# A change to a kernel

A Trainium2 kernel in raw Bass. Each change is traced through the code before it is run; then its result is given, and at the end why.

## The inputs

From the reference program:

~~~python
kernel_name = 'mk_adaln_ffn_d1_seqx_r8_1f7107'
~~~

The reference program's inputs, by name, type and shape:

~~~text
x: float32 [32, 32, 256]
itok_B_1_198: int32 [32]
L0_cond_weights: float32 [200, 32, 32]
L0_ffn_gate_w: float32 [256, 8]
L0_ffn_w1: float32 [8, 256, 1024]
L0_ffn_b1: float32 [8, 1024]
L0_ffn_w2: float32 [8, 1024, 256]
L0_ffn_b2: float32 [8, 256]
L0_ffn_wd: float32 [8, 256, 32]
L0_ffn_wu: float32 [8, 32, 256]
L0_ffn_sw1: float32 [256, 1024]
L0_ffn_sb1: float32 [1024]
L0_ffn_sw2: float32 [1024, 256]
L0_ffn_sb2: float32 [256]
L0_ffn_swd: float32 [256, 32]
L0_ffn_swu: float32 [32, 256]
~~~

## The kernel

This version passes the check below. Parts that the changes do not touch are left out, as marked.

~~~python
from contextlib import ExitStack
import concourse.bass as bass
from concourse import mybir
F32 = mybir.dt.float32
F32R = mybir.dt.float32r
BF16 = mybir.dt.bfloat16
I32 = mybir.dt.int32
U32 = mybir.dt.uint32
ALU = mybir.AluOpType
ACT = mybir.ActivationFunctionType
AX_X = mybir.AxisListType.X
P = 128
B, C, D = 32, 32, 256
T = B * C
NT = T // P
SPT = P // C
E, K = 8, 2
H = 4 * D
RANK = 32
CAP = int(T * 1.25 / E)
SLOTS = K * CAP
SHARED_SCALE = 0.2
KD = D // P
NF = H // P
HT = NF + 1
HALF = T // 2
HTILES = HALF // P
QUARTER = HALF // 2
QTILES = QUARTER // P
EARLY = HTILES + QTILES
LAST = E + 2
ROW = D + 4
VALUES = 5
ST = (SLOTS + P - 1) // P
ST_ROWS = [min(P, SLOTS - s * P) for s in range(ST)]
LEAST = K * T // E
TILES = [ST] * (E - 1) + [LEAST // P]
SCATTERS = sum(TILES)
CHUNKS = 4
LATE_LO = 1
FC = H // CHUNKS
# ... lines 42 to 50 stand in the diff
WARM_UP = 4
# ... lines 52 to 57 stand in the diff
N_BIAS = N_BIAS1 + N_SBIAS1
LOW = 3 * RANK
LOW_GATE = LOW + 2 * E
def build(nc, x, itok, cond_w, gate_w, w1, b1, w2, b2, wd, wu, sw1, sb1, sw2, sb2, swd, swu, out, slot_rows, cond_rows):
    with ExitStack() as ctx:
        def sb(name, shape, dt=F32):
            return ctx.enter_context(nc.sbuf_tensor(name, shape, dt))
        def bank(name):
            return ctx.enter_context(nc.psum_tensor(name, [P, 512], F32))
        def sem(name):
            return ctx.enter_context(nc.semaphore(name))
        hid_ps = [bank(f"hid_ps{i}") for i in range(3)]
        y_ps = [bank(f"y_ps{i}") for i in range(2)]
        turn_ps = [bank(f"turn_ps{i}") for i in range(2)]
        row_ps = bank("row_ps")
        ident = sb("ident", [P, P])
        before = sb("before", [P, P], BF16)
# ... lines 75 to 122 left out
        bias_rows = sb("bias_rows", [P, P])
        bias_t = sb("bias_t", [P, N_BIAS])
        less_high = sb("less_high", [P, 1])
        empty_row = sb("empty_row", [P, D])
# ... lines 127 to 133 stand in the diff
        xct_l = sb("xct_l", [P, KD, T], F32R)
        slot_in = [sb(f"slot_in{i}", [P, ST, D]) for i in range(2)]
        xs_h = sb("xs_h", [P, KD, SLOTS], F32R)
        xs_l = sb("xs_l", [P, KD, SLOTS], F32R)
        key_values = [sb(f"key_values{k}", [P, NT, VALUES, E * ST], BF16) for k in range(K)]
        low_gate_h, low_gate_l = [x[:, :, 0:LOW_GATE] for x in (xs_h, xs_l)]
# ... lines 140 to 142 left out
        y_row = sb("y_row", [P, ST, D])
        w1_raw = sb("w1_raw", [P, KD, H])
        wd_raw = sb("wd_raw", [P, KD, RANK])
        w2_raw = sb("w2_raw", [P, NF, D])
        wu_raw = sb("wu_raw", [P, D])
        w1_h = [sb(f"w1_h{i}", [P, KD, H], F32R) for i in range(2)]
        w1_l = [sb(f"w1_l{i}", [P, KD, H], F32R) for i in range(2)]
        wd_h = [sb(f"wd_h{i}", [P, KD, 3, RANK], F32R) for i in range(2)]
        wd_l = [sb(f"wd_l{i}", [P, KD, 3, RANK], F32R) for i in range(2)]
        w2_h = [sb(f"w2_h{i}", [P, NF, D], F32R) for i in range(2)]
# ... lines 153 to 160 stand in the diff
        low_s = sb("low_s", [P, HALF], F32R)
        low_last = xct_h[:, 0, 0:QUARTER]
        itok_in = sem("itok_in")
        x_loaded = [sem(f"x_loaded{h}") for h in range(2)]
# ... lines 165 to 170 left out
        cond_in = sem("cond_in")
        w1b_in = sem("w1b_in")
        slots_in = [sem(f"slots_in{i}") for i in range(2)]
        x_rows_out = [sem(f"x_rows_out{h}") for h in range(2)]
        spare_out = sem("spare_out")
        base_out = sem("base_out")
        combined = sem("combined")
# ... lines 178 to 195 stand in the diff
        gate_hi = sem("gate_hi")
        gate_lo = sem("gate_lo")
        logits_made = sem("logits_made")
        scores_copied = sem("scores_copied")
        bias_turned = sem("bias_turned")
        bias_ready = sem("bias_ready")
# ... lines 202 to 224 left out
        hid_made = sem("hid_made")
        hid_gelu = sem("hid_gelu")
# ... lines 227 to 240 left out
        slots_sided = sem("slots_sided")
        x_v = x.rearrange("b c f -> (b c) f").rearrange("(t p) f -> p t f", p=P)
        out_v = out[0:T, :].rearrange("(t p) f -> p t f", p=P)
# ... lines 244 to 267 stand in the diff
            if v > 0:
                return wd_h[par][:, :, :, :], wd_l[par][:, :, :, :]
            return [w[:, :, 0:LOW].rearrange("p k (g r) -> p k g r", g=3) for w in (low_gate_h, low_gate_l)]
        def made_count(u, j):
            if u == 1 and j == 0:
                return 2
            return hid_count(u, j) + (1 if u == 0 and j > 0 else 0)
        def hid_banks(u):
            if u == 0:
                six = [hid_ps[2], y_ps[1], y_ps[0], hid_ps[0], hid_ps[1], turn_ps[1]]
                return six + six[:HT - len(six)]
            if u == 1:
                return [row_ps] + [hid_ps[j % 3] for j in range(1, HT)]
            return turn_ps + hid_ps + turn_ps[:1] + hid_ps
        def hid_bank(u, j):
            return hid_banks(u)[j]
# ... lines 284 to 290 stand in the diff
        TURNED_AT = 2
        def y_before(v):
            return EARLY + sum(KD if e < ROWS_FROM else TILES[e] for e in range(v - 2))
        block = ctx.enter_context(nc.Block())
        @block.sync
        def _(sp):
            at_rank = {}
            def load_first(v):
                if v == 1:
                    sp.wait_ge(order_known, 1)
                if v <= E:
                    e = at_rank[v] = sp.value_load(order[0:1, v - 1:v], min_val=0, max_val=E - 1)
                if v <= E:
                    sp.wait_ge(wd_lo, v)
                    sp.dma_start(wd_raw[:, :, :], wd_v[e]).then_inc(wd_in, 16)
                sp.wait_ge(wu_lo, v)
                for g in range(3):
                    sp.dma_start(wu_raw[g * RANK:(g + 1) * RANK, :], wu[e] if v <= E else swu).then_inc(wu_in, 16)
                sp.dma_start(wu_raw[LOW:LOW + 2, :],
                             (b2[e] if v <= E else sb2).partition_broadcast(2)).then_inc(wu_in, 16)
                sp.wait_ge(w1_lo, v * CHUNKS)
                sp.dma_start(w1_raw[:, :, :], w1_v[e] if v <= E else sw1_v).then_inc(w1_in, 16)
            def load_second(v):
                sp.wait_ge(w2_lo, v * CHUNKS)
                sp.dma_start(w2_raw[:, :, :], w2_v[at_rank[v]] if v <= E else sw2_v).then_inc(w2_in, 16)
            sp.dma_start(itok_col[:, :], itok.rearrange("(b a) -> b a", a=1)).then_inc(itok_in, 16)
# ... lines 317 to 323 stand in the diff
            sp.dma_start(w2_raw[:, :, :], sw2_v).then_inc(w2_in, 16)
            for g in range(3):
                sp.dma_start(wu_raw[g * RANK:(g + 1) * RANK, :], swu).then_inc(wu_in, 16)
# ... lines 327 to 335 stand in the diff
            sp.dma_start(spare_v, empty_row[0:64, :].unsqueeze(1).to_broadcast([64, SLOTS // 64, D])).then_inc(spare_out, 16)
            sp.wait_ge(x_loaded[1], 16)
            sp.dma_start(out_v[:, EARLY:NT, :], x_in[:, EARLY:NT, :]).then_inc(base_out, 16)
            sp.wait_ge(base_done, HTILES)
            sp.dma_start(out_v[:, 0:HTILES, :], base[:, 0:HTILES, :]).then_inc(base_out, 16)
            load_first(2)
            load_second(2)
            sp.wait_ge(base_done, EARLY)
            sp.dma_start(out_v[:, HTILES:EARLY, :], base[:, HTILES:EARLY, :]).then_inc(base_out, 16)
# ... lines 345 to 347 left out
            sp.wait_ge(spare_out, 16)
            sp.wait_ge(combined, 16 * SCATTERS)
            sp.dma_start(base[:, EARLY:NT, :], out_v[:, EARLY:NT, :]).then_inc(sums_back, 16)
            for t in range(EARLY, NT):
                cols = slice(0, D if t < NT - 1 else P)
                sp.wait_ge(base_done, t + 1)
                sp.dma_start(out_v[:, t, cols], base[:, t, cols]).then_inc(base_out, 16)
            sp.wait_ge(base_out, 16 * (4 + QTILES))
        @block.gpsimd
        def _(pool):
            pool.memset(ident[:, :], 0.0).then_inc(ident_made, 1)
# ... lines 359 to 363 left out
            pool.indirect_dma_start(
                out=cond_g[:, :], out_offset=None, in_=cond_v,
                in_offset=bass.IndirectOffsetOnAxis(ap=itok_col[:, 0:1].bitcast(U32), axis=0)).then_inc(cond_in, 16)
# ... lines 367 to 388 left out
            def wd_hi_part(v, par):
                if v >= 2:
                    pool.wait_ge(hid_made, hid_before(v))
# ... lines 392 to 399 left out
            def gather(e, par):
                if e >= 2:
                    pool.wait_ge(slots_turned, (e - 1) * KD)
                for s in range(TILES[e]):
                    n = ST_ROWS[s]
                    pool.indirect_dma_start(
                        out=slot_in[par][0:n, s, :], out_offset=None, in_=x_rows,
                        in_offset=bass.IndirectOffsetOnAxis(ap=slot_src[0:n, e, s:s + 1].bitcast(U32),
                                                            axis=0)).then_inc(slots_in[par], 16)
            def combine(e, par):
# ... lines 410 to 412 left out
                for i, s in enumerate(rows_tiles(e) if e >= ROWS_FROM else range(ST)):
# ... lines 414 to 416 left out
                    pool.indirect_dma_start(
                        out=out, out_offset=bass.IndirectOffsetOnAxis(ap=slot_tok[0:n, e, s:s + 1].bitcast(U32), axis=0),
                        in_=y_row[0:n, s, :], in_offset=None,
# ... lines 420 to 431 stand in the diff
                                 w2_raw[:, c * FT:(c + 1) * FT, :]).then_inc(w2_hi, 1)
            wu_hi_part(0, 0)
            ranks = [0]
            def rank(ins):
                ranks[0] += 1
                ins.then_inc(ranking, 1)
                pool.wait_ge(ranking, ranks[0])
            def rank_experts():
# ... lines 440 to 443 left out
                rank(pool.tensor_tensor(tie[:, :], tie[:, :], col_of[:, 0, :], ALU.subtract))
                rank(pool.tensor_tensor(is_more[:, :, :], tie[:, :].unsqueeze(1).to_broadcast([P, E, E]),
                                        tie[:, :].unsqueeze(2).to_broadcast([P, E, E]), ALU.subtract))
# ... lines 447 to 450 left out
                rank(pool.tensor_tensor(has_rank[:, :, :], rank_at[:, :].unsqueeze(1).to_broadcast([P, E, E]),
                                        row_of[:, :, :], ALU.subtract))
# ... lines 453 to 458 left out
                for i, s in enumerate(STEPS_AT):
                    ins = pool.tensor_scalar(steps_down[:, i, :], rank_at[:, :], float(s), float(STEP), ALU.is_ge, ALU.mult)
                ins.then_inc(rank_ready, 1)
            rank_experts()
            wd_hi_part(1, 1)
# ... lines 464 to 470 stand in the diff
            def period(e, par):
                if e + 2 < E:
                    gather(e + 2, par)
# ... lines 474 to 484 left out
        @block.scalar
        def _(act):
            act.dma_start(bias_rows[0:N_BIAS1, :], b1.rearrange("e (t p) -> (e t) p", p=P)).then_inc(biases_in, 16)
            act.dma_start(bias_rows[N_BIAS1:N_BIAS1 + N_SBIAS1, :],
                          sb1.rearrange("(t p) -> t p", p=P)).then_inc(biases_in, 16)
            def w1_chunk(v, par, c):
                if c == 0:
                    act.wait_ge(w1_in, 16 * (v + 1))
                act.activation(w1_h[par][:, :, c * FC:(c + 1) * FC], w1_raw[:, :, c * FC:(c + 1) * FC],
                               ACT.Copy).then_inc(w1_hi, 1)
            def w2_chunk(v, par, c):
# ... lines 496 to 499 left out
                act.activation(w2_h[par][:, c * FT:(c + 1) * FT, :], w2_raw[:, c * FT:(c + 1) * FT, :],
                               ACT.Copy).then_inc(w2_hi, 1)
            act.wait_ge(warm_set, 1)
# ... lines 503 to 534 stand in the diff
                    act.wait_ge(y_made, HTILES)
                if u == 0 and j < 3:
                    pass
                else:
                    act.wait_ge(hid_split, hid_count(u, j) - 3)
                src = hid_bank(u, j)
                if j == 0:
                    act.activation(gelu_f[2 * RANK:3 * RANK, 0, 0:n], src[2 * RANK:3 * RANK, 0:n], ACT.Gelu)
                    act.activation(low_s[0:LOW, 0:n], src[0:LOW, 0:n], ACT.Gelu).then_inc(hid_gelu, 1)
                else:
                    act.activation(gelu_f[:, j % 3, 0:n], src[:, 0:n], ACT.Gelu, bias=bias(j - 1))
                    act.activation(hid_h[:, j - 1, 0:n], src[:, 0:n], ACT.Gelu, bias=bias(j - 1)).then_inc(hid_gelu, 1)
            def slots_hi_part():
                for k in range(KD):
                    act.activation(xs_h[:, k, :], turn_ps[k][:, 0:SLOTS], ACT.Copy).then_inc(slots_hi, 1)
            shared_bias = lambda f: bias_t[:, N_BIAS1 + f:N_BIAS1 + f + 1]
# ... lines 551 to 571 stand in the diff
                gelu_tile(1, j, QUARTER, shared_bias)
            for c in range(CHUNKS):
                w1_chunk(1, 1, c)
            for c in range(CHUNKS):
# ... lines 576 to 579 left out
            def period(e, par):
# ... lines 581 to 583 left out
                for c in range(CHUNKS):
                    w1_chunk(e + 2, par, c)
# ... lines 586 to 588 left out
                for c in range(CHUNKS):
                    w2_chunk(e + 2, par, c)
                for m in range(KD if e < ROWS_FROM else 0):
                    act.wait_ge(y_made, y_before(e + 2) + (m + 1))
                    act.activation(y_t[:, m, :], y_ps[m][:, 0:SLOTS], ACT.Copy).then_inc(y_copied, 1)
# ... lines 594 to 597 left out
            act.wait_ge(base_done, NT + 1)
            act.dma_start(out_v[:, NT - 1, P:D], base[:, NT - 1, P:D]).then_inc(base_out, 16)
        @block.vector
# ... lines 601 to 607 stand in the diff
            dve.memset(less_high[RANK:2 * RANK, :], -1.0)
            dve.memset(less_high[LOW:LOW + 1, :], -1.0)
            dve.memset(low_s[LOW:LOW + 2, :].bitcast(F32), 1.0).then_inc(low_ready, 1)
            def w1_chunk(c, par, v):
                dve.wait_ge(w1_hi, v * CHUNKS + c + 1)
                cols = slice(c * FC, (c + 1) * FC)
                dve.tensor_tensor(w1_l[par][:, :, cols], w1_raw[:, :, cols], w1_h[par][:, :, cols].bitcast(F32),
                                  ALU.subtract).then_inc(w1_lo, 1)
            def w2_chunk(c, par, v):
                dve.wait_ge(w2_hi, v * CHUNKS + c + 1)
                rows = slice(c * FT, (c + 1) * FT)
                dve.tensor_tensor(w2_l[par][:, rows, :], w2_raw[:, rows, :], w2_h[par][:, rows, :].bitcast(F32),
                                  ALU.subtract).then_inc(w2_lo, 1)
            def wd_part(par, v):
                dve.wait_ge(wd_hi, v + 1)
                hi, lo = wd_pair(v, par)
                dve.tensor_tensor(lo, wd_raw[:, :, :].unsqueeze(2).to_broadcast([P, KD, 3, RANK]), hi.bitcast(F32),
                                  ALU.subtract).then_inc(wd_lo, 1)
# ... lines 626 to 630 left out
            def split_tile(u, j, n):
                dve.wait_ge(hid_gelu, hid_count(u, j))
                if j == 0:
                    lo = slice(2 * RANK, 3 * RANK)
                    dve.tensor_tensor(low_s[lo, 0:n], gelu_f[lo, 0, 0:n], low_s[lo, 0:n].bitcast(F32),
                                      ALU.subtract).then_inc(hid_split, 1)
                else:
                    dve.tensor_tensor(hid_l[:, j - 1, 0:n], gelu_f[:, j % 3, 0:n], hid_h[:, j - 1, 0:n].bitcast(F32),
                                      ALU.subtract).then_inc(hid_split, 1)
# ... lines 640 to 648 stand in the diff
            dve.tensor_tensor(low_gate_h[:, :, LOW + E:LOW_GATE], gate_raw[:, :, :],
                              low_gate_h[:, :, LOW:LOW + E].bitcast(F32), ALU.subtract).then_inc(gate_lo, 1)
            wd_part(0, 0)
# ... lines 652 to 671 stand in the diff
                ins.then_inc(route, 1)
                dve.wait_ge(route, steps[0])
            def over_e(ap):
                return ap.unsqueeze(2).to_broadcast([P, NT, E])
            dve.wait_ge(logits_made, 1)
            step(dve.tensor_reduce(logits[:, :, :], turn_ps[0][:, 0:NT * 2 * E].rearrange(
# ... lines 678 to 690 left out
            def centre():
                dve.tensor_tensor(expd[:, :, 0:E], logits[:, :, :], over_e(top[0][:, :]), ALU.subtract)
                dve.tensor_tensor(expd[:, :, E], top[1][:, :], top[0][:, :], ALU.subtract).then_inc(centred, 1)
# ... lines 694 to 725 left out
            def key_tokens():
# ... lines 727 to 734 left out
                for k in range(K):
                    ins = dve.tensor_tensor(keyed[:, :, k, :, :], picked[:, :, k, :].unsqueeze(3).to_broadcast([P, NT, E, ST]),
                                            in_tile[:, :, k, :].unsqueeze(2).to_broadcast([P, NT, E, ST]), ALU.mult)
                step(ins)
            def value_tokens():
# ... lines 740 to 743 left out
                                      values[:, :, k, :].unsqueeze(3).to_broadcast([P, NT, VALUES, E * ST]),
                                      ALU.mult).then_inc(keyed_made, 1)
                step(dve.tensor_tensor(used_by[:, :], used[:, 0, :], used[:, 1, :], ALU.add))
# ... lines 747 to 753 stand in the diff
                    1).to_broadcast([P, n, NF, E]), has_rank[:, ranks, :].unsqueeze(2).to_broadcast([P, n, NF, E]),
                    ALU.mult).then_inc(bias_picked, 1)
                dve.wait_ge(bias_picked, 1 + (ranks.start > 0))
                dve.tensor_reduce(bias_s[:, ranks, :], picks[:, ranks, :, :], AX_X, ALU.add).then_inc(bias_sorted, 1)
            def side_data():
                dve.wait_ge(map_made, 1)
                turned = turn_ps[1][:, 0:VALUES * E * ST].rearrange("p (v e s) -> p v e s", v=VALUES, e=E)
# ... lines 761 to 775 left out
            def shared_row(t):
                dve.wait_ge(y_made, t + 1)
                dve.scalar_tensor_tensor(out=base[:, t, :], in0=y_ps[t % 2][:, 0:D], scalar=SHARED_SCALE,
                                         in1=x_in[:, t, :], op0=ALU.mult, op1=ALU.add).then_inc(base_done, 1)
            def slots_lo_part(e):
                for k in range(KD):
                    dve.wait_ge(slots_hi, e * KD + (k + 1))
                    dve.tensor_tensor(xs_l[:, k, :], turn_ps[k][:, 0:SLOTS], xs_h[:, k, :].bitcast(F32),
                                      ALU.subtract).then_inc(slots_lo, 1)
            def weigh_rows(e, par):
# ... lines 786 to 788 left out
                for s in range(ST):
                    n = ST_ROWS[s]
                    dve.wait_ge(y_turned, e * ST + (1 if s == 0 else ST))
                    src = y_ps[0][0:n, 0:D] if s == 0 else row_ps[0:n, (s - 1) * D:s * D]
                    dve.tensor_scalar(y_row[0:n, s, :], src, slot_w[0:n, e, s:s + 1], None,
                                      ALU.mult).then_inc(y_weighted, 1)
            def weigh_made(e):
                dve.wait_ge(combined, e * (16 * ST))
                dve.wait_ge(slots_sided, 1)
                for i, s in enumerate(rows_tiles(e)):
                    n = ST_ROWS[s]
                    dve.wait_ge(y_made, y_before(e + 2) + (i + 1))
# ... lines 801 to 809 stand in the diff
            split_tile(0, 3, HALF)
            centre()
            split_tile(0, 4, HALF)
            split_tile(0, 5, HALF)
            wu_part(0, 0)
            for j in range(6, HT):
                split_tile(0, j, HALF)
# ... lines 817 to 830 left out
            for j in range(HT):
                split_tile(1, j, QUARTER)
# ... lines 833 to 845 left out
            def low_of_last():
                dve.wait_ge(low_last_gelu, 1)
                lo = slice(2 * RANK, LOW)
                dve.tensor_tensor(low_last[lo, :], base[lo, NT - 1, :], low_last[lo, :].bitcast(F32),
                                  ALU.subtract).then_inc(low_last_made, 1)
                dve.memset(low_last[LOW:P, :].bitcast(F32), 0.0).then_inc(low_ready, 1)
                dve.wait_ge(low_ready, 3)
                dve.memset(low_last[LOW:LOW + 2, :].bitcast(F32), 1.0).then_inc(low_last_made, 1)
# ... lines 854 to 882 left out
            def last_row(t):
                dve.wait_ge(y_made, y_before(LAST) + (t - EARLY + 1))
                dve.wait_ge(sums_back, 16)
                for cols in [slice(0, D)] if t < NT - 1 else [slice(k * P, (k + 1) * P) for k in range(KD)]:
                    dve.scalar_tensor_tensor(out=base[:, t, cols], in0=y_ps[t % 2][:, cols], scalar=SHARED_SCALE,
                                             in1=base[:, t, cols], op0=ALU.mult, op1=ALU.add).then_inc(base_done, 1)
            weigh_made(E - 1)
            for j in range(1, HT):
                split_tile(LAST, j, QUARTER)
                if j == 2:
                    w2_chunk(CHUNKS - 1, 1, E + 1)
            for t in range(EARLY, NT):
                last_row(t)
        @block.tensor
        def _(pe):
            def three(out_ap, l_h, l_l, r_h, r_l, start, stop):
                pe.matmul(out_ap, l_h, r_h, start=start, stop=False)
                pe.matmul(out_ap, l_h, r_l, start=False, stop=False)
                return pe.matmul(out_ap, l_l, r_h, start=False, stop=stop)
            pe.wait_ge(consts, 1)
            with pe.Fori(0, WARM_UP) as _:
                for _ in range(10):
                    pe.matmul(y_ps[0][:, 0:P], ones[:, :], ones[:, :], start=True, stop=True)
            pe.wait_ge(ident_made, 2)
            pe.wait_ge(cond_in, 16)
            for d in range(TURN_D, C):
# ... lines 909 to 944 stand in the diff
                w = K * E
                for s in range(NT, 0, -1):
                    pe.matmul(turn_ps[0][:, s * w:(NT + 1) * w], ones[:, :], flat[:, 0:(NT + 1 - s) * w],
                              start=(s == NT), stop=False, skip_group_check=True)
# ... lines 949 to 972 stand in the diff
                    ins = three(dst, l_h, l_l, x_h[:, k, cols], x_l[:, k, cols], k == 0, k == KD - 1)
                ins.then_inc(hid_made, 1)
            def shared_out(h, t, midway=lambda: None):
                n = h * HTILES + t
# ... lines 977 to 981 left out
                elif n == 0:
                    pe.wait_ge(hid_gelu, hid_count(0, HT - 1))
                dst = y_ps[n % 2][:, 0:D]
                cols = slice(t * P, (t + 1) * P)
                pe.matmul(dst, low_s[:, cols], wu_s[0][:, :], start=True, stop=False)
                for f in range(NF):
                    if n == 0 and f % FT == 0:
                        pe.wait_ge(w2_lo, f // FT + 1)
                    if f == NF // 2:
# ... lines 991 to 993 left out
                    ins = three(dst, hid_h[:, f, cols], hid_l[:, f, cols], w2_h[0][:, f, :], w2_l[0][:, f, :],
                                False, f == NF - 1)
                ins.then_inc(y_made, 1)
            def expert_out(e, m, par, size):
                v = e + 1
                if m == 0:
                    pe.wait_ge(w2_lo, v * CHUNKS + CHUNKS)
# ... lines 1001 to 1005 left out
                dst = y_ps[m][:, 0:size]
                cols = slice(m * P, (m + 1) * P)
                pe.wait_ge(hid_split, hid_count(e + 2, 0))
                pe.matmul(dst, wu_s[par][:, cols], low_s[:, 0:size], start=True, stop=False)
                for f in range(NF):
                    if m == 0:
                        pe.wait_ge(hid_split, hid_count(e + 2, f + 1))
                    ins = three(dst, w2_h[par][:, f, cols], w2_l[par][:, f, cols], hid_h[:, f, 0:size],
                                hid_l[:, f, 0:size], False, f == NF - 1)
                ins.then_inc(y_made, 1)
            def rows_out(e, par, size):
                v = e + 1
                pe.wait_ge(w2_lo, v * CHUNKS + CHUNKS)
                pe.wait_ge(wu_lo, v + 1)
                pe.wait_ge(y_weighted, e * ST)
                pe.wait_ge(hid_split, hid_count(e + 2, 0))
                tiles = [s for s in rows_tiles(e) if size > s * P]
                for s in tiles:
                    n = min(P, size - s * P)
                    dst = rows_bank[s][0:n, 0:D]
                    cols = slice(s * P, s * P + n)
                    pe.matmul(dst, low_s[:, cols], wu_s[par][:, :], start=True, stop=False)
                    for f in range(NF):
                        if s == tiles[0]:
                            pe.wait_ge(hid_split, hid_count(e + 2, f + 1))
                        ins = three(dst, hid_h[:, f, cols], hid_l[:, f, cols], w2_h[par][:, f, :], w2_l[par][:, f, :],
                                    False, f == NF - 1)
                    ins.then_inc(y_made, 1 + (TILES[e] - len(tiles) if s == tiles[0] else 0))
            def turn_slots(e, par, tiles):
# ... lines 1035 to 1040 left out
                for k in range(KD):
                    if e > 0:
                        pe.wait_ge(hid_gelu, hid_count(e + 1, max(j for j in range(HT) if hid_bank(e + 1, j) is turn_ps[k])))
                    for s in range(tiles):
                        ins = pe.transpose(turn_ps[k][:, s * P:(s + 1) * P], slot_in[par][:, s, k * P:(k + 1) * P],
                                           ident[:, :])
                    ins.then_inc(slots_turned, 1)
            def turn_results(e):
# ... lines 1049 to 1051 left out
                for m in range(KD):
                    if m > 0:
                        pe.wait_ge(y_copied, e * KD + (m + 1))
                    for s in range(ST):
                        n = ST_ROWS[s]
                        dst = (y_ps[0][0:n, m * P:(m + 1) * P] if s == 0
                               else row_ps[0:n, (s - 1) * D + m * P:(s - 1) * D + (m + 1) * P])
                        ins = pe.transpose(dst, y_t[:, m, s * P:s * P + n], ident[:, :])
                        if m == KD - 1:
                            ins.then_inc(y_turned, 1)
            def map_slots():
                pe.wait_ge(keyed_made, K)
                for k in range(K):
                    pe.wait_ge(at_place_made, k + 1)
                    for t in range(NT):
                        ins = pe.matmul(turn_ps[1][:, 0:VALUES * E * ST], at_place[:, t, k, :],
                                        key_values[k][:, t, :, :].rearrange("p v g -> p (v g)"),
                                        start=(k == 0 and t == 0), stop=(k == K - 1 and t == NT - 1))
                ins.then_inc(map_made, 1)
            half_cols = [slice(h * HALF, (h + 1) * HALF) for h in range(2)]
            first_cols = [slice(0, HALF), slice(HALF, HALF + QUARTER)]
            hidden(0, 0, 0, 0, xct_h, xct_l, half_cols[0], HALF)
            hidden(1, 0, 0, 0, xct_h, xct_l, half_cols[1], HALF)
# ... lines 1075 to 1084 stand in the diff
                    if h == 0 and j == COUNT_AT:
# ... lines 1086 to 1094 stand in the diff
                else:
                    shared_out(h, 0)
                    shared_out(h, 1, lambda: turn_slots(0, 0, ST))
            def last_quarter():
                for j in range(1, HT):
                    hidden(LAST, j, 1, E + 1, xct_h, xct_l, slice(HALF + QUARTER, T), QUARTER)
                pe.wait_ge(w2_lo, (E + 2) * CHUNKS)
# ... lines 1102 to 1104 left out
                for t in range(QTILES):
                    dst = y_ps[(EARLY + t) % 2][:, 0:D]
                    cols = slice(t * P, (t + 1) * P)
                    pe.matmul(dst, low_last[:, cols], wu_s[1][:, :], start=True, stop=False)
                    for f in range(NF):
                        if t == 0:
                            pe.wait_ge(hid_split, hid_count(LAST, f + 1))
                        ins = three(dst, hid_h[:, f, cols], hid_l[:, f, cols], w2_h[1][:, f, :], w2_l[1][:, f, :],
                                    False, f == NF - 1)
                    ins.then_inc(y_made, 1)
            def experts(sizes):
                for e, size in enumerate(sizes):
# ... lines 1117 to 1154 left out
~~~

## The check

Each version is built for the chip and then run in the instruction-level simulator with its race detector on. The run must end, and the outputs must be finite and agree with the reference within bounds. A version can fail by a data race, a semaphore race, a deadlock, NaN or inf, wrong values, a read of memory that it has not written, or a refusal by the build. The simulator fills memory that was never written with NaN and refuses most reads of bytes that still belong to an earlier tile.

## Change 1, to the kernel above

~~~diff
--- before.py
+++ after.py
@@ -42,9 +42,8 @@
 FT = NF // CHUNKS
 FEW = 2 * P + P // 4
 STEP = P // 8
-COUNT_AT = 4
+COUNT_AT = 5
 MAP_AT = 2
-TOKENS_AFTER = (3, 4, 5, 6)
 ROWS_FROM = E // 2
 STEPS_AT = (2, 4)
 SIZES = [FEW - STEP * sum(r >= s for s in STEPS_AT) for r in range(E)]
@@ -52,6 +51,7 @@
 WARM_ON = 20
 TURN_D = C // 2
 ON_ACT, ON_POOL = (3, 2), (1, 0)
+ROWS_ON_ACT, ROWS_ON_DVE = (0, 1), (2, 3)
 OUT_OF_REACH = -1.0e30
 PAST_END = float(1 << 20)
 N_BIAS1, N_SBIAS1 = E * NF, NF
@@ -127,7 +127,8 @@
         warm_act = sb("warm_act", [P, 1])
         x_in = sb("x_in", [P, NT, D])
         cond_g = sb("cond_g", [B, C * C])
-        cond_diag = sb("cond_diag", [P, NT, P])
+        cond_b = sb("cond_b", [P, NT, C])
+        picks = sb("picks", [P, E, NF, E])
         token_row = sb("token_row", [P, NT, D])
         base = sb("base", [P, NT, D])
         xct_h = sb("xct_h", [P, KD, T], F32R)
@@ -153,8 +154,7 @@
         w2_l = [sb(f"w2_l{i}", [P, NF, D], F32R) for i in range(2)]
         wu_s = [sb(f"wu_s{i}", [P, D], F32R) for i in range(2)]
         gelu_f = sb("gelu_f", [P, 3, HALF])
-        scores = token_row[0:2 * E, :, :].rearrange("p t f -> p (t f)")[:, 0:T]
-        xct_f = base[:, :, :].rearrange("p t f -> p (t f)").rearrange("p (k n) -> p k n", k=KD)
+        scores = base[0:2 * E, :, :].rearrange("p t f -> p (t f)")[:, 0:T]
         cond_t = gelu_f[0:C, :, :].rearrange("p r n -> p (r n)")[:, 0:C * B]
         hid_h = sb("hid_h", [P, NF, HALF], F32R)
         hid_l = sb("hid_l", [P, NF, HALF], F32R)
@@ -178,18 +178,17 @@
         consts = sem("consts")
         ident_made = sem("ident_made")
         empty_made = sem("empty_made")
-        diag_zero = sem("diag_zero")
         cond_turned = sem("cond_turned")
         cond_spread = sem("cond_spread")
-        diag_dve = sem("diag_dve")
-        diag_act = sem("diag_act")
-        diag_pool = sem("diag_pool")
+        blocks_dve = sem("blocks_dve")
+        blocks_act = sem("blocks_act")
+        blocks_pool = sem("blocks_pool")
+        tokens_made = sem("tokens_made")
+        rows_by_act = sem("rows_by_act")
+        rows_by_dve = sem("rows_by_dve")
         xct_made = sem("xct_made")
         xct_hi = sem("xct_hi")
         xct_lo = sem("xct_lo")
-        xct_kept = sem("xct_kept")
-        rows_made = sem("rows_made")
-        rows_copied = sem("rows_copied")
         rows_zero = sem("rows_zero")
         warm_set = sem("warm_set")
         low_ready = sem("low_ready")
@@ -244,24 +243,30 @@
         spare_v = out[T:T + SLOTS, :].rearrange("(p j) f -> p j f", p=64)
         cond_v = cond_w.rearrange("s c d -> s (c d)")
         cond_dc = cond_g[:, :].rearrange("b (c d) -> b d c", c=C)
-        diag_v = cond_t.rearrange("c (d t g) -> c g t d", d=C, g=SPT)
+        block_v = cond_t.rearrange("c (d t g) -> c g t d", d=C, g=SPT)
         sw1_v = sw1.rearrange("(k p) f -> p k f", p=P)
         swd_v = swd.rearrange("(k p) r -> p k r", p=P)
         sw2_v = sw2.rearrange("(t p) f -> p t f", p=P)
         x_rows = slot_rows.rearrange("a b -> (a b)")[0:T * D].rearrange("(t f) -> t f", f=D)
-        x_rows_v = x_rows.rearrange("(t p) f -> p t f", p=P)
+        x_rows_v = x_rows.rearrange("(t g c) f -> t c g f", g=SPT, c=C)
         w1_v = w1.rearrange("e (k p) f -> e p k f", p=P)
         w2_v = w2.rearrange("e (t p) f -> e p t f", p=P)
         wd_v = wd.rearrange("e (k p) r -> e p k r", p=P)
         def hid_count(u, j):
             return u * HT + (j + 1) - (1 if u == LAST else 0)
-        def diag_part(h, g):
-            t = slice(h * HTILES, (h + 1) * HTILES)
-            return cond_diag[g * C:(g + 1) * C, t, g * C:g * C + TURN_D], diag_v[:, g, t, 0:TURN_D]
-        def spread_part(h, g):
-            t = slice(h * HTILES, (h + 1) * HTILES)
+        def turned_part(g):
+            return cond_b[g * C:(g + 1) * C, :, 0:TURN_D], block_v[:, g, :, 0:TURN_D]
+        def spread_part(g):
             spread = y_ps[1][0:C, :].rearrange("c (d t g) -> c g t d", t=NT, g=SPT)
-            return cond_diag[g * C:(g + 1) * C, t, g * C + TURN_D:(g + 1) * C], spread[:, g, t, :]
+            return cond_b[g * C:(g + 1) * C, :, TURN_D:C], spread[:, g, :, :]
+        tokens_ps = [[hid_ps[2], y_ps[0], row_ps, turn_ps[1]], [hid_ps[0], hid_ps[1], turn_ps[0], y_ps[1]]]
+        def row_part(h, g):
+            return token_row[:, h * SPT + g, :], tokens_ps[h][g][:, 0:D]
+        xct_ps = [[y_ps[0], turn_ps[1]], [hid_ps[0], hid_ps[1]]]
+        def in_order(ap):
+            return ap[:, :].rearrange("p (g t c) -> p t g c", g=SPT, t=HTILES)
+        def half_tiles(ap):
+            return ap.rearrange("p (t g c) -> p t g c", t=HTILES, g=SPT)
         def hid_before(v):
             return v * HT
         def wd_pair(v, par):
@@ -284,7 +289,6 @@
         def held_by(u, j):
             tiles = [i for i in range(1 if u == LAST else 0, j) if hid_banks(u)[i] is hid_banks(u)[j]]
             return tiles[-1] if tiles else None
-        token_bank = [hid_bank(0, j) for j in TOKENS_AFTER]
         rows_bank = [y_ps[0], y_ps[1], row_ps]
         def rows_tiles(e):
             return [ST - 1] * (TILES[e] == ST) + list(range(ST - 1))
@@ -317,7 +321,7 @@
             sp.dma_start(x_in[:, 0:HTILES, :], x_v[:, 0:HTILES, :]).then_inc(x_loaded[0], 16)
             sp.dma_start(gate_raw[:, :, :], gate_w.rearrange("(k p) e -> p k e", p=P)).then_inc(gate_in, 16)
             sp.dma_start(wd_raw[:, :, :], swd_v).then_inc(wd_in, 16)
-            sp.wait_ge(cond_in, 16)
+            sp.wait_ge(x_loaded[0], 16)
             sp.dma_start(x_in[:, HTILES:NT, :], x_v[:, HTILES:NT, :]).then_inc(x_loaded[1], 16)
             sp.dma_start(w1_raw[:, :, 0:H // 2], sw1_v[:, :, 0:H // 2]).then_inc(w1_in, 16)
             sp.dma_start(w1_raw[:, :, H // 2:H], sw1_v[:, :, H // 2:H]).then_inc(w1b_in, 16)
@@ -327,9 +331,11 @@
             sp.wait_ge(rows_zero, 1)
             sp.dma_start(wu_raw[LOW:LOW + 2, :], sb2.partition_broadcast(2)).then_inc(wu_in, 16)
             for h in range(2):
-                sp.wait_ge(rows_copied, (h + 1) * NT // 4)
-                half = slice(h * HTILES, (h + 1) * HTILES)
-                sp.dma_start(x_rows_v[:, half, :], token_row[:, half, :]).then_inc(x_rows_out[h], 16)
+                sp.wait_ge(rows_by_act, (h + 1) * len(ROWS_ON_ACT))
+                sp.wait_ge(rows_by_dve, (h + 1) * len(ROWS_ON_DVE))
+                for t in range(HTILES):
+                    sp.dma_start(x_rows_v[h * HTILES + t], token_row[t * C:(t + 1) * C, h * SPT:(h + 1) * SPT, :]).then_inc(
+                        x_rows_out[h], 16)
             load_first(1)
             load_second(1)
             sp.wait_ge(empty_made, 1)
@@ -420,12 +426,10 @@
                         compute_op=ALU.add).then_inc(combined, 16)
             wd_hi_part(0, 0)
             pool.wait_ge(wd_hi, 1)
-            pool.wait_ge(diag_zero, 1)
             pool.wait_ge(cond_turned, 1)
-            for h in range(2):
-                for i, g in enumerate(ON_POOL):
-                    pool.tensor_copy(*diag_part(h, g)).then_inc(diag_pool, 1)
-                    pool.wait_ge(diag_pool, h * len(ON_POOL) + i + 1)
+            for g in ON_POOL:
+                pool.tensor_copy(*turned_part(g)).then_inc(blocks_pool, 1)
+            pool.wait_ge(blocks_pool, len(ON_POOL))
             pool.wait_ge(w2_in, 16)
             for c in range(CHUNKS):
                 pool.tensor_copy(w2_h[0][:, c * FT:(c + 1) * FT, :],
@@ -464,7 +468,7 @@
             wu_hi_part(1, 1)
             pool.wait_ge(sources_known, 1)
             for h in range(2):
-                pool.wait_ge(x_rows_out[h], 16)
+                pool.wait_ge(x_rows_out[h], 16 * HTILES)
             gather(0, 0)
             pool.wait_ge(slots_in[0], 16 * ST)
             gather(1, 1)
@@ -503,32 +507,34 @@
             act.activation(warm_act[:, :], warm_act[:, :], ACT.Gelu)
             act.wait_ge(gate_in, 16)
             act.activation(low_gate_h[:, :, LOW:LOW + E], gate_raw[:, :, :], ACT.Copy).then_inc(gate_hi, 1)
-            act.wait_ge(diag_zero, 1)
             act.wait_ge(cond_turned, 1)
-            for h in range(2):
-                for g in ON_ACT:
-                    act.activation(*diag_part(h, g), ACT.Copy).then_inc(diag_act, 1)
+            for g in ON_ACT:
+                act.activation(*turned_part(g), ACT.Copy).then_inc(blocks_act, 1)
             act.wait_ge(bias_turned, 1)
-            act.activation(bias_t[:, :], row_ps[:, 0:N_BIAS], ACT.Copy).then_inc(bias_ready, 1)
+            act.activation(bias_t[:, :], hid_ps[0][:, 0:N_BIAS], ACT.Copy).then_inc(bias_ready, 1)
+            def copy_rows(h):
+                act.wait_ge(tokens_made, h + 1)
+                for g in ROWS_ON_ACT:
+                    act.activation(*row_part(h, g), ACT.Copy).then_inc(rows_by_act, 1)
             def xct_hi_half(h):
                 for k in range(KD):
                     act.wait_ge(xct_made, h * KD + k + 1)
-                    src = hid_ps[k] if h == 0 else turn_ps[k]
-                    act.activation(xct_h[:, k, h * HALF:(h + 1) * HALF], src[:, :], ACT.Copy).then_inc(xct_hi, 1)
-            def copy_rows(b):
-                act.wait_ge(rows_made, b + 1)
-                act.activation(token_row[:, 2 * b:2 * b + 2, :],
-                               token_bank[b][:, :].rearrange("p (t f) -> p t f", t=2), ACT.Copy).then_inc(rows_copied, 1)
-            def keep_xct(h):
-                for k in range(KD):
-                    act.wait_ge(xct_lo, h * KD + k + 1)
-                    src = hid_ps[k] if h == 0 else turn_ps[k]
-                    act.activation(xct_f[:, k, h * HALF:(h + 1) * HALF], src[:, :], ACT.Copy).then_inc(xct_kept, 1)
+                    act.activation(half_tiles(xct_h[:, k, h * HALF:(h + 1) * HALF]), in_order(xct_ps[h][k]),
+                                   ACT.Copy).then_inc(xct_hi, 1)
+            def copy_scores(h):
+                act.wait_ge(hid_made, made_count(h, 0))
+                act.activation(scores[:, h * HALF:(h + 1) * HALF], hid_bank(h, 0)[LOW:LOW_GATE, :],
+                               ACT.Copy).then_inc(scores_copied, 1)
+            copy_rows(0)
+            copy_rows(1)
             xct_hi_half(0)
             xct_hi_half(1)
             for c in range(CHUNKS // 2):
                 w1_chunk(0, 0, c)
-            keep_xct(1)
+            copy_scores(0)
+            act.wait_ge(w1b_in, 16)
+            w1_chunk(0, 0, CHUNKS // 2)
+            copy_scores(1)
             def gelu_tile(u, j, n, bias):
                 act.wait_ge(hid_made, made_count(u, j))
                 if u == 1 and j == 0:
@@ -551,21 +557,15 @@
             for j in range(HT):
                 gelu_tile(0, j, HALF, shared_bias)
                 if j == 0:
-                    keep_xct(0)
-                    act.wait_ge(w1b_in, 16)
-                if j < CHUNKS // 2:
-                    w1_chunk(0, 0, CHUNKS // 2 + j)
+                    w1_chunk(0, 0, CHUNKS - 1)
                 if j == COUNT_AT:
                     act.wait_ge(pos_made, 1)
                     act.activation(used_raw[:, :, :], turn_ps[0][:, NT * K * E:(NT + 1) * K * E].rearrange(
                         "p (k e) -> p k e", k=K), ACT.Copy).then_inc(used_copied, 1)
-            for b in range(NT // 2):
-                copy_rows(b)
             act.wait_ge(centred, 1)
             act.activation(expd[:, :, :], expd[:, :, :], ACT.Exp).then_inc(expd_made, 1)
             act.activation(warm_act[:, :], warm_act[:, :], ACT.Gelu)
             last_cols = slice(QUARTER, 2 * QUARTER)
-            act.wait_ge(rows_made, NT // 2)
             act.activation(base[2 * RANK:LOW, NT - 1, :], row_ps[2 * RANK:LOW, last_cols], ACT.Gelu)
             act.activation(low_last[0:LOW, :], row_ps[0:LOW, last_cols], ACT.Gelu).then_inc(low_last_gelu, 1)
             for j in range(HT):
@@ -601,7 +601,6 @@
         def _(dve):
             dve.memset(warm_act[:, :], 0.0).then_inc(warm_set, 1)
             dve.memset(wu_raw[LOW:P, :], 0.0).then_inc(rows_zero, 1)
-            dve.memset(cond_diag[:, :, :], 0.0).then_inc(diag_zero, 1)
             dve.memset(less_high[:, :], 0.0)
             dve.memset(low_s[LOW:P, :].bitcast(F32), 0.0).then_inc(low_ready, 1)
             dve.wait_ge(low_ready, 1)
@@ -640,9 +639,12 @@
             dve.wait_ge(cond_in, 16)
             dve.transpose(cond_t[:, 0:TURN_D * B], cond_dc[:, 0:TURN_D, :]).then_inc(cond_turned, 1)
             dve.wait_ge(cond_spread, 1)
+            for g in range(SPT):
+                dve.tensor_copy(*spread_part(g)).then_inc(blocks_dve, 1)
             for h in range(2):
-                for g in range(SPT):
-                    dve.tensor_copy(*spread_part(h, g)).then_inc(diag_dve, 1)
+                dve.wait_ge(tokens_made, h + 1)
+                for g in ROWS_ON_DVE:
+                    dve.tensor_copy(*row_part(h, g)).then_inc(rows_by_dve, 1)
             dve.wait_ge(gate_in, 16)
             dve.wait_ge(gate_hi, 1)
             dve.memset(low_gate_l[:, :, LOW:LOW_GATE].bitcast(F32), 0.0)
@@ -652,20 +654,13 @@
             def xct_lo_half(h):
                 for k in range(KD):
                     dve.wait_ge(xct_hi, h * KD + k + 1)
-                    src = hid_ps[k] if h == 0 else turn_ps[k]
                     cols = slice(h * HALF, (h + 1) * HALF)
-                    dve.tensor_tensor(xct_l[:, k, cols], src[:, :], xct_h[:, k, cols].bitcast(F32),
-                                      ALU.subtract).then_inc(xct_lo, 1)
-            def copy_scores(h):
-                dve.wait_ge(hid_made, made_count(h, 0))
-                dve.tensor_copy(scores[:, h * HALF:(h + 1) * HALF], hid_bank(h, 0)[LOW:LOW_GATE, :]).then_inc(scores_copied, 1)
+                    dve.tensor_tensor(half_tiles(xct_l[:, k, cols]), in_order(xct_ps[h][k]),
+                                      half_tiles(xct_h[:, k, cols].bitcast(F32)), ALU.subtract).then_inc(xct_lo, 1)
             xct_lo_half(0)
             xct_lo_half(1)
-            w1_chunk(0, 0, 0)
-            copy_scores(0)
-            copy_scores(1)
-            w1_chunk(1, 0, 0)
-            split_tile(0, 0, HALF)
+            for c in range(CHUNKS - 1):
+                w1_chunk(c, 0, 0)
             steps = [0]
             def step(ins):
                 steps[0] += 1
@@ -747,7 +742,6 @@
                 for i in range(len(STEPS_AT)):
                     step(dve.tensor_tensor(used_by[:, :], used_by[:, :], steps_down[:, i, :], ALU.add))
                 dve.tensor_reduce(most_used[:, :], used_by[:, :], AX_X, ALU.max).then_inc(used_known, 1)
-            picks = cond_diag[:, :, :].rearrange("p t n -> p (t n)")[:, 0:E * NF * E].rearrange("p (r f e) -> p r f e", r=E, f=NF)
             def sort_biases(ranks):
                 n = ranks.stop - ranks.start
                 dve.tensor_tensor(picks[:, ranks, :, :], bias_t[:, 0:N_BIAS1].rearrange("p (e f) -> p f e", e=E).unsqueeze(
@@ -801,9 +795,9 @@
                     dve.tensor_scalar(y_row[0:n, s, :], rows_bank[s][0:n, 0:D], slot_w[0:n, e, s:s + 1], None,
                                       ALU.mult).then_inc(y_weighted, 1)
             choose(0)
+            split_tile(0, 0, HALF)
             choose(1)
             dve.engine_nop().then_inc(chosen_made, 1)
-            w1_chunk(2, 0, 0)
             split_tile(0, 1, HALF)
             split_tile(0, 2, HALF)
             w1_chunk(3, 0, 0)
@@ -909,36 +903,37 @@
                 ins = pe.transpose(y_ps[1][0:C, (d - TURN_D) * B:(d - TURN_D + 1) * B], cond_dc[:, d, :], ident[0:B, 0:B])
             ins.then_inc(cond_spread, 1)
             pe.wait_ge(biases_in, 32)
-            pe.transpose(row_ps[:, 0:N_BIAS], bias_rows[0:N_BIAS, :], ident[0:N_BIAS, 0:N_BIAS]).then_inc(bias_turned, 1)
+            pe.transpose(hid_ps[0][:, 0:N_BIAS], bias_rows[0:N_BIAS, :], ident[0:N_BIAS, 0:N_BIAS]).then_inc(bias_turned, 1)
             for _ in range(WARM_ON):
                 pe.matmul(y_ps[0][:, 0:P], ones[:, :], ones[:, :], start=True, stop=True)
+            pe.wait_ge(blocks_dve, SPT)
+            pe.wait_ge(blocks_act, len(ON_ACT))
+            pe.wait_ge(blocks_pool, len(ON_POOL))
             for h in range(2):
-                pe.wait_ge(diag_dve, (h + 1) * SPT)
-                pe.wait_ge(diag_act, (h + 1) * len(ON_ACT))
-                pe.wait_ge(diag_pool, (h + 1) * len(ON_POOL))
                 pe.wait_ge(x_loaded[h], 16)
+                if h == 1:
+                    pe.wait_ge(bias_ready, 1)
+                for t in range(HTILES):
+                    for g in range(SPT):
+                        block = slice(g * C, (g + 1) * C)
+                        ins = pe.matmul(tokens_ps[h][g][t * C:(t + 1) * C, 0:D],
+                                        cond_b[block, h * HTILES + t, :], x_in[block, h * HTILES + t, :],
+                                        start=True, stop=True)
+                ins.then_inc(tokens_made, 1)
+            for h in range(2):
+                pe.wait_ge(rows_by_act, (h + 1) * len(ROWS_ON_ACT))
+                pe.wait_ge(rows_by_dve, (h + 1) * len(ROWS_ON_DVE))
                 for k in range(KD):
-                    dst = hid_ps[k] if h == 0 else turn_ps[k]
-                    for t in range(HTILES):
-                        ins = pe.matmul(dst[:, t * P:(t + 1) * P], x_in[:, h * HTILES + t, k * P:(k + 1) * P],
-                                        cond_diag[:, h * HTILES + t, :], start=True, stop=True)
+                    for g in range(SPT):
+                        ins = pe.transpose(xct_ps[h][k][:, g * P:(g + 1) * P],
+                                           token_row[:, h * SPT + g, k * P:(k + 1) * P], ident[:, :])
                     ins.then_inc(xct_made, 1)
-            def make_rows(b):
-                pe.wait_ge(xct_kept, 2 * KD)
-                pe.wait_ge(hid_gelu, hid_count(0, TOKENS_AFTER[b]))
-                for t in (2 * b, 2 * b + 1):
-                    for k in range(KD):
-                        ins = pe.transpose(token_bank[b][:, (t % 2) * D + k * P:(t % 2) * D + (k + 1) * P],
-                                           xct_f[:, k, t * P:(t + 1) * P], ident[:, :])
-                ins.then_inc(rows_made, 1)
             def gate_tokens():
                 pe.wait_ge(scores_copied, 2)
-                pe.wait_ge(xct_kept, 1)
                 for t in range(NT):
                     ins = pe.transpose(turn_ps[0][:, t * 2 * E:(t + 1) * 2 * E], scores[:, t * P:(t + 1) * P],
                                        ident[0:2 * E, 0:2 * E])
                 ins.then_inc(logits_made, 1)
-            pe.wait_ge(bias_ready, 1)
             def count_before():
                 pe.wait_ge(chosen_made, 1)
                 flat = chosen[:, :, :, :].rearrange("p t k e -> p (t k e)")
@@ -949,24 +944,32 @@
                 ins = pe.matmul(turn_ps[0][:, 0:NT * w], before[:, :], flat, start=False, stop=True,
                                 skip_group_check=True)
                 ins.then_inc(pos_made, 1)
+            def shared_low(h, x_h, x_l, cols, n):
+                pe.wait_ge(gate_lo, 1)
+                dst = hid_bank(h, 0)[0:LOW_GATE, 0:n]
+                for k in range(KD):
+                    pe.wait_ge(xct_hi, h * KD + k + 1)
+                    pe.matmul(dst, low_gate_h[:, k, :], x_h[:, k, cols], start=(k == 0), stop=False)
+                    pe.matmul(dst, low_gate_l[:, k, :], x_h[:, k, cols], start=False, stop=False)
+                for k in range(KD):
+                    pe.wait_ge(xct_lo, h * KD + k + 1)
+                    ins = pe.matmul(dst, low_gate_h[:, k, :], x_l[:, k, cols], start=False, stop=(k == KD - 1))
+                ins.then_inc(hid_made, 1)
             def hidden(u, j, par, v, x_h, x_l, cols, n):
                 if j > 0 and (j - 1) % FT == 0:
                     pe.wait_ge(w1_lo, v * CHUNKS + ((j - 1) // FT + 1))
                 if j == 0:
                     pe.wait_ge(wd_lo, v + 1)
                 if u < 2 and j == 0:
-                    pe.wait_ge(gate_lo, 1)
-                    pe.wait_ge(xct_lo, (u + 1) * KD)
+                    return shared_low(u, x_h, x_l, cols, n)
                 elif held_by(u, j) is not None:
                     pe.wait_ge(hid_gelu, hid_count(u, held_by(u, j)))
                 elif u == 1:
                     pe.wait_ge(hid_gelu, hid_count(0, HT - 1))
-                m = P if j > 0 else LOW if u > 1 else LOW_GATE
+                m = P if j > 0 else LOW
                 dst = hid_bank(u, j)[0:m, 0:n]
                 for k in range(KD):
-                    if j == 0 and u < 2:
-                        l_h, l_l = low_gate_h[:, k, :], low_gate_l[:, k, :]
-                    elif j == 0:
+                    if j == 0:
                         l_h, l_l = (w[:, k, :, :].rearrange("p g r -> p (g r)") for w in (wd_h[par], wd_l[par]))
                     else:
                         l_h, l_l = (w[:, k, (j - 1) * P:j * P] for w in (w1_h[par], w1_l[par]))
@@ -1075,10 +1078,6 @@
             for h in range(2):
                 cols = first_cols[h]
                 for j in range(1, HT):
-                    if h == 1 and j == 1:
-                        pe.wait_ge(rows_copied, NT // 2)
-                    if h == 0 and 3 <= j < 3 + KD:
-                        pe.wait_ge(xct_kept, KD + j - 2)
                     hidden(h, j, 0, 0, xct_h, xct_l, cols, cols.stop - cols.start)
                     if h == 0 and j == 1:
                         gate_tokens()
@@ -1086,9 +1085,6 @@
                         count_before()
                     if h == 1 and j == MAP_AT:
                         map_slots()
-                if h == 0:
-                    for b in range(NT // 2):
-                        make_rows(b)
                 if h == 0:
                     for t in range(HTILES):
                         shared_out(h, t)
~~~

### Trace

1. The diff, hunk by hunk.
- Constants: `COUNT_AT` 4→5; `TOKENS_AFTER` gone; `ROWS_ON_ACT`, `ROWS_ON_DVE` added.
- Buffers: `cond_diag` out; `cond_b` [P,8,32] and `picks` [P,8,8,8] in; `scores` moves from `token_row` to `base`; `xct_f` gone.
- Semaphores: diag, kept and rows families out; blocks, `tokens_made`, `rows_by_*` in.
- Helpers: `turned_part`, `spread_part`, `tokens_ps`, `row_part`, `xct_ps`, `in_order`, `half_tiles`, new `x_rows_v`.
- SP: the second x load waits for `x_loaded[0]`; row stores become four DMAs per half.
- Pool: two block copies; the gather waits for 16 * HTILES.
- ACT: block copies, bias from `hid_ps[0]`, row copies, xct high halves, scores, reordered w1 chunks.
- DVE: no big memset; spread, row copies, low halves, three w1 chunks, `split_tile(0, 0)` between the chooses.
- PE: 32x32-tiled token matmuls, transposes, `shared_low`; `make_rows` removed.

2. Space. `cond_diag` was 8·128·4 = 4096 bytes per partition; `cond_b` takes 1024 and `picks` 2048. The total falls by 1024 bytes.

3. Is `cond_b` complete and correctly indexed? The transpose gives `cond_t[c, d*32+b]`, with b = 4t+g. `block_v[:, g, :, 0:TURN_D]` is [c,t,d], copied to partitions 32g+c, d = 0..15. `spread_part` fills d = 16..31 from 16·32 = 512 columns. ACT takes g = 3,2 and Pool g = 1,0 for the first part; DVE takes all four g for the second. PE waits for blocks_dve 4, blocks_act 2, blocks_pool 2. The zeros of the old block diagonal are not needed, because each matmul contracts only its 32 partitions. Without the intermediate Pool wait the two copies still write disjoint partitions and read one source. Closed.

4. Token matmuls: first h=0,t=0,g=0 writes `hid_ps[2][0:32]`; middle t=2,g=1 writes `y_ps[0][64:96]`; last h=1,t=3,g=3 writes `y_ps[1][96:128]`. K=32, M=32, N=256. The Trainium skill (PSUM) says two row tiles must not write one bank × quadrant together, and one start clears a bank × quadrant. Do different g share a bank? No: each g has its own of four, and the eight banks over both h are distinct. Different t occupy different quadrants. Starts at 0/32/64/96 match the tile positions named by the TensorE page. One increment on the last matmul suffices, since matmuls complete in program order there.

5. Who held these banks earlier? `y_ps[1]` held the spread, read by DVE before blocks_dve reaches 4. `hid_ps[0]` held the bias, and `pe.wait_ge(bias_ready, 1)` precedes h=1. `y_ps[0]` held only PE warm-ups. Closed.

6. Row copies: ACT reads g 0,1 and DVE g 2,3, in distinct banks. All 128 partitions and 256 columns are written before `tokens_made`. During h=0 copies PE may write h=1 tokens, in disjoint banks. Transposes for h=0 wait for counts 2 and 2, then write `y_ps[0]` and `turn_ps[1]`, whose rows are already out; remaining h=1 reads use `hid_ps[0]`, `hid_ps[1]`, `turn_ps[0]`, `y_ps[1]`. For h=1 counts 4 and 4 free `hid_ps[0]`, `hid_ps[1]`.

7. Is the token order kept? `token_row[32t+c, 4h+g]` is token (4h+t)·128+32g+c. The store `x_rows_v[4h+t]` is [c,g,f], matching `token_row[t*C:(t+1)*C, h*SPT:(h+1)*SPT, :]`. In PSUM the column is 128g+32t+c; `in_order` turns (g t c) into t,g,c, and `half_tiles` splits the destination (t g c). They agree, with three free dims as in `wd_part`. Four stores per half give 64, and Pool waits for `16 * HTILES` = 64.

8. `shared_low`: two hi terms per k, then the lo term, start at k=0 hi, stop at the last lo. The three products are unchanged. Waits: xct_hi 1,2 then xct_lo 1,2; for h=1, 3,4. `wd_lo` is waited just before, and `gate_lo` inside. Banks `hid_ps[2]` and `row_ps` held h=0 rows g 0 and 2, freed by rows counts.

9. Later banks: hidden(0,1) on `y_ps[1]`, freed by rows_by_dve 4; (0,2) on `y_ps[0]` and (0,5) on `turn_ps[1]`, freed by xct_lo 2; (0,3),(0,4) on `hid_ps[0]`, `hid_ps[1]`, freed by xct_lo 4; (0,6) waits for the gelu of tile 0, which follows `copy_scores(0)` on ACT. hidden(1,1) still waits for `hid_count(0, HT - 1)`, so removing `rows_copied` leaves no reader uncovered.

10. Scores in `base[0:16]`, tiles 0..3. ACT writes after hid_made 1 and 2; PE reads after scores_copied 2. The first printed DVE write is `shared_row`, after y_made, which follows `gate_tokens` on PE. The ACT write to `base[2 * RANK:LOW, NT - 1, :]` lies in partitions 64..95. `low_last` overwrites `xct_h[:, 0, 0:256]`; ACT has by then passed hid_made 10, after every half-0 hidden tile. The dropped rows_made wait guarded only `xct_f` and token banks.

11. Can it deadlock? ACT needs bias_turned, then tokens; PE needs bias_ready for h=1, which ACT raises before `copy_rows(0)`. DVE chunks 0..2 need w1_hi 3; ACT gives it after `copy_scores(0)`, which needs only hidden(0,0). hidden(0,1), (0,3), (0,5) need w1_lo 1, 2, 3, all before choosing. gelu(0,3) needs hid_split 1, given by `split_tile(0, 0)` after `choose(0)`; gelu(0,5) needs 3, given after `choose(1)`. count_before follows hidden(0,5) and needs `chosen_made`, raised after both chooses. ACT waits for pos_made after gelu(0,5). Chunk 3 needs w1_hi 4, raised after gelu(0,0), and serves hidden(0,7). No cycle.

12. `used_raw` reads `turn_ps[0]` on ACT. Could DVE read positions there at once? The printed DVE order has `split_tile(0, 8)` before the left-out choosing code; that split waits for gelu(0,8), issued after ACT's copy and, by the ACT strict FIFO, behind it. The position reads themselves are in left-out lines. Nothing printed conflicts.

13. Aliases: `gelu_f` over `cond_t` is overwritten by gelu only after hid_made, itself behind the block counts. bias_t reaches its first gelu through bias_ready, PE and hid_made. `picks` is written before its reduce under `bias_picked`.

14. No fault follows from the printed lines. The riskiest new access is the packed token matmuls, with four row tiles in flight; `tokens_ps[h][g]`, one bank per row tile, closes it, and the `rows_by_*` waits close the reuse. Residual doubt is the builder's treatment of fp32 tiles starting at partition 96 and the left-out lines. The forecast is a pass.

Verdict before the run: it passes the check (chance of passing: 84 in 100).

### Result

The version passed the check. It also gave the right result on a Trainium2 chip.

## Why change 1 passed

A near version failed with a data race:

~~~text
PsumBankConflict: PSUM bank conflict (core 0): Activation READ(y_ps1) and the earlier DVE READ(y_ps1) both use PSUM bank 4, partitions 0-31, and nothing orders them: the earlier instruction is DVE instruction #11 and engine Activation is only synchronized with DVE instructions through #8.
Prior Instruction I-1260 : DVE TensorCopy out=[dt.float32@cond_b_set+16400:[[256, 32], [32, 8], [1, 16]]] in=[dt.float32@y_ps1_set+2:[[512, 32], [4, 8], [32, 16]]]  update:S[blocks_dve]++1
[cut]
~~~

From that version to this one (the hunks that bear on the fault; 3 others are left out):

~~~diff
--- before.py
+++ after.py
@@ -52,5 +52,4 @@
 TURN_D = C // 2
 ON_ACT, ON_POOL = (3, 2), (1, 0)
-SPREAD_ON_ACT = (3,)
 ROWS_ON_ACT, ROWS_ON_DVE = (0, 1), (2, 3)
 OUT_OF_REACH = -1.0e30
@@ -512,7 +511,4 @@
             for g in ON_ACT:
                 act.activation(*turned_part(g), ACT.Copy).then_inc(blocks_act, 1)
-            act.wait_ge(cond_spread, 1)
-            for g in SPREAD_ON_ACT:
-                act.activation(*spread_part(g), ACT.Copy).then_inc(blocks_act, 1)
             act.wait_ge(bias_turned, 1)
             act.activation(bias_t[:, :], hid_ps[0][:, 0:N_BIAS], ACT.Copy).then_inc(bias_ready, 1)
@@ -645,6 +641,5 @@
             dve.wait_ge(cond_spread, 1)
             for g in range(SPT):
-                if g not in SPREAD_ON_ACT:
-                    dve.tensor_copy(*spread_part(g)).then_inc(blocks_dve, 1)
+                dve.tensor_copy(*spread_part(g)).then_inc(blocks_dve, 1)
             for h in range(2):
                 dve.wait_ge(tokens_made, h + 1)
@@ -912,17 +907,18 @@
             for _ in range(WARM_ON):
                 pe.matmul(y_ps[0][:, 0:P], ones[:, :], ones[:, :], start=True, stop=True)
-            pe.wait_ge(blocks_dve, SPT - len(SPREAD_ON_ACT))
-            pe.wait_ge(blocks_act, len(ON_ACT) + len(SPREAD_ON_ACT))
+            pe.wait_ge(blocks_dve, SPT)
+            pe.wait_ge(blocks_act, len(ON_ACT))
             pe.wait_ge(blocks_pool, len(ON_POOL))
             for h in range(2):
                 pe.wait_ge(x_loaded[h], 16)
+                if h == 1:
+                    pe.wait_ge(bias_ready, 1)
                 for t in range(HTILES):
                     for g in range(SPT):
                         block = slice(g * C, (g + 1) * C)
-                        ins = pe.matmul(tokens_ps[g][t * C:(t + 1) * C, h * D:(h + 1) * D],
+                        ins = pe.matmul(tokens_ps[h][g][t * C:(t + 1) * C, 0:D],
                                         cond_b[block, h * HTILES + t, :], x_in[block, h * HTILES + t, :],
                                         start=True, stop=True)
                 ins.then_inc(tokens_made, 1)
-            pe.wait_ge(bias_ready, 1)
             for h in range(2):
                 pe.wait_ge(rows_by_act, (h + 1) * len(ROWS_ON_ACT))
~~~

The place most easily broken is `y_ps[1]` just after `cond_spread`: every `spread_part(g)` reads partitions 0-31 of that one bank, whichever quadrant of `cond_b` it fills.

In this version one engine does all four reads, through `dve.tensor_copy(*spread_part(g)).then_inc(blocks_dve, 1)` over `range(SPT)`. PE waits for `blocks_dve` to reach 4 before any token matmul.

The near version gave g=3 to ACT with `act.activation(*spread_part(g), ACT.Copy)`. ACT's wait for `cond_turned` orders it only after DVE's transpose, and for the spread both engines waited only for PE's `cond_spread`, so nothing ordered ACT's read with those of DVE. The message names DVE #11, I-1260. Its output offset 16400 is 64·256+16 and its input offset is 2, so it is the g=2 copy. Its bank 4, partitions 0-31, is also what ACT reads.

The deciding rule is in the message and in the Trainium skill (PSUM): two engines may not touch one bank × quadrant together, two reads included. Disjoint columns and disjoint `cond_b` destinations do not help.

The later row copies keep the rule too, as ACT and DVE read different g, each in a bank of its own.

The trace in hindsight. The forecast was right. Steps 3 and 5 reach the deciding place: DVE copies all four g, and `y_ps[1]` is "read by DVE before blocks_dve reaches 4". They do not say that a second reading engine would itself conflict; step 6 applies that separation only to the row copies.

One phrase is false: step 12 puts `split_tile(0, 8)` before "the left-out choosing code", but `choose(0)` and `choose(1)` are called before that split, in printed lines. Recounted: 4096-1024-2048 = 1024 bytes saved, eight distinct token banks, 16·4 = 64 for the stores, and hid_made 10 after the last half-0 tile.

Step 12 rested on left-out position reads. The simulator pass settles the builder's acceptance of fp32 tiles at partition 96, and the right result on trn2 supports it.

To carry over. When copies out of one PSUM bank are shared between ACT and DVE, compare the bank and partitions that each reads, not only the destinations; two reads of one bank × quadrant need an order too.
